# A change to a kernel

A Trainium2 kernel in raw Bass. Each change is traced through the code before it is run; then its result is given, and at the end why.

## The inputs

The reference program's inputs, by name, type and shape:

~~~text
x: float32 [16, 256, 128]
ctx_768: float32 [16, 64, 96]
L0_attn_Wqkv: float32 [384, 128]
L0_attn_Wout: float32 [128, 128]
L0_attn_bout: float32 [128]
L0_xattn_Wq: float32 [128, 128]
L0_xattn_Wk: float32 [96, 128]
L0_xattn_Wv: float32 [96, 128]
L0_xattn_Wo: float32 [128, 128]
L0_xattn_bo: float32 [128]
L0_ffn_gate_w: float32 [64, 128]
L0_ffn_gate_b: float32 [64]
L0_ffn_w1: float32 [64, 88, 128]
L0_ffn_w2: float32 [64, 128, 88]
L0_ffn_w3: float32 [64, 88, 128]
L0_ffn_ws1: float32 [176, 128]
L0_ffn_ws2: float32 [128, 176]
L0_ffn_ws3: float32 [176, 128]
L1_attn_W_qkv: float32 [128, 3072]
L1_attn_b_qkv: float32 [3072]
L1_attn_W_out: float32 [1024, 128]
L1_attn_b_out: float32 [128]
L1_xattn_Wq: float32 [128, 1024]
L1_xattn_Wk: float32 [96, 1024]
L1_xattn_Wv: float32 [96, 1024]
L1_xattn_Wo: float32 [1024, 128]
L1_xattn_bo: float32 [128]
L1_ffn_router_prob: float32 [4, 256, 4]
L1_ffn_norm_w: float32 [128]
L1_ffn_norm_b: float32 [128]
L1_ffn_q_w: float32 [128, 128]
L1_ffn_q_b: float32 [128]
L1_ffn_k_w: float32 [128, 128]
L1_ffn_k_b: float32 [128]
L1_ffn_v_w: float32 [128, 128]
L1_ffn_v_b: float32 [128]
L1_ffn_o_w: float32 [128, 128]
L1_ffn_o_b: float32 [128]
~~~

## The kernel

This version passes the check below. Parts that the changes do not touch are left out, as marked.

~~~python
import numpy as np
import concourse.bass as bass
from concourse import mybir
from contextlib import ExitStack
FP32 = mybir.dt.float32
BF16 = mybir.dt.bfloat16
I32 = mybir.dt.int32
U32 = mybir.dt.uint32
ALU = mybir.AluOpType
ACT = mybir.ActivationFunctionType
AX = mybir.AxisListType
SEQS, T, D = 16, 256, 128
TOK = SEQS * T
CTX, DC = 64, 96
E, TOPK, CAP = 64, 6, 64
# ... lines 16 to 20 left out
AB = (0, 1)
# ... lines 22 to 26 left out
        self.big = dh == 64
        self.per = 32 // dh if not self.big else 0
        self.keys = CTX if ctx else T
L0 = Attn("L0", 16, 8, causal="inf", scale=8.0 ** -0.5)
L0X = Attn("L0X", 8, 16, ctx=True, scale=0.25)
L1 = Attn("L1", 16, 64, causal="add", scale=0.125)
L1X = Attn("L1X", 16, 64, ctx=True, scale=0.125)
L1F = Attn("L1F", 8, 16, scale=float(D) ** -0.5)
NESTED = [(e, D >> e) for e in range(4)]
S_STEPS = {L0: [(jp, kind) for jp in range(2) for kind in ("low", "high0", "high1")],
# ... lines 37 to 96 left out
    at = [n % len(stream) for n, stream in zip(aheads, streams)]
# ... lines 98 to 111 left out
    kind, a = step[0], step[1]
# ... lines 113 to 125 left out
    if kind in ("D", "L", "C", "CK", "RN", "RL", "Z", "Y") or kind == "W" and step[3]:
        return []
    return ["M"]
def tilings(step):
    kind, a = step[0], step[1]
    narrow = not isinstance(a, Attn) or not a.big
    if kind in ("C", "CK", "D", "L", "RN", "RL", "Z", "Y"):
        return ()
    if kind in ("S", "T") and a in (L0, L1):
        return ((32, 128), (32, 32)) if narrow else ((64, 128), (64, 64))
    if kind in ("S", "T") and a is L1X:
        return ((128, 128),)
    if kind == "T" or kind == "S" and a is L1F:
# ... lines 139 to 149 stand in the diff
    out, now = set(), None
    for step in 2 * [step for step, _ in steps]:
        own = tilings(step)
        if len(own) == 2:
# ... lines 154 to 157 left out
class Ledger:
    def __init__(self, tag, steps):
        self.use, self.per, self.ahead = {}, [0] * UNITS, dict(steps)
        self.last = [0] * UNITS
        rings = RINGS[tag]
        turn = {k: 0 for k in rings}
        for step, ahead in steps:
# ... lines 165 to 174 left out
def decoder_program(nc, inp, out):
    ctx = ExitStack()
    with ctx:
        def sb(name, shape, dt=FP32):
            return ctx.enter_context(nc.sbuf_tensor(name, shape, dt))
        def sem(name):
            return ctx.enter_context(nc.semaphore(name))
        def pair(name, shape, dt=FP32):
            return [sb(f"{name}{s}", shape, dt) for s in AB]
        flat = lambda t: t.rearrange("p a b -> p (a b)")
# ... lines 185 to 189 left out
        ident = sb("ident", [128, 128])
        ident_b = sb("ident_b", [128, 128], BF16)
        neg_ident = sb("neg_ident", [128, 128], BF16)
        ident_inf = sb("ident_inf", [128, 128], BF16)
        ident_add = sb("ident_add", [128, 128], BF16)
        tri_s = sb("tri_s", [128, 3, 128], BF16)
        tri_t = sb("tri_t", [128, 4, 128], BF16)
        sel_h = sb("sel_h", [128, 16, 128], BF16)
        head_mask = sb("head_mask", [128, 24])
        slot_mask = sb("slot_mask", [128, 6])
        ones_g = sb("ones_g", [128, 2, 4, 32])
        ones_x = sb("ones_x", [128, 4, 32])
# ... lines 202 to 208 stand in the diff
        wx_q = w_early[:, 128:256]
        wx_kv = w_early[0:DC, 256:512]
        gate_w = w_early[:, 512:576]
# ... lines 212 to 214 left out
        b0_o = sb("b0_o", [128, 128])
        bx_o = sb("bx_o", [128, 128])
        w_shared = sb("w_shared", [128, 4 * FI + 256])
# ... lines 218 to 254 left out
        kt = pair("kt", [128, 8, T])
# ... lines 256 to 259 left out
        kx_ab = sb("kx", [128, 2, 512])
        a_xb = [flat(t[:, 0:4, :]) for t in kb]
        xb = [t[:, 1, :] for t in qb]
        xt_x = [t[:, 0, :] for t in qt]
        shift_big = [flat(t[:, :, :]).bitcast(BF16) for t in ctx_rows]
        kxb = pair("kxb", [128, 8, CTX], BF16)
        vx = pair("vx", [128, 8, CTX])
        va = pair("va", [128, 768])
# ... lines 268 to 274 stand in the diff
        rpart = pair("rpart", [128, 128], BF16)
        rdiag = pair("rdiag", [128, 2, 128], BF16)
        rec = pair("rec", [128, 32])
        km = {L0: [t[:, 0:4, :] for t in kt], L1F: [kx_ab[:, s, :].rearrange("p (i k) -> p i k", i=2) for s in AB],
              L0X: [t[:, 4, 0:128].rearrange("p (i k) -> p i k", i=2) for t in kt]}
        kx0 = [t[:, 7, 0:CTX] for t in kt]
        x_sum = [t[:, 7, :].rearrange("p (t d) -> p t d", t=2) for t in kt]
        x_ffn = x3_in
        att0 = [t[:, 5, :].rearrange("p (t d) -> p t d", t=2) for t in kt]
        att0_t = [t[:, 6, :] for t in kt]
# ... lines 285 to 288 left out
        qb_x = [t[:, 1, :] for t in qb]
        prob_x = [t[:, 0, :].rearrange("p (j q) -> p j q", j=4) for t in v_big]
        heads_x = [t[:, 1, 0:512] for t in v_big]
# ... lines 292 to 298 stand in the diff
        stats = pair("stats", [128, 2, 6])
        moments = pair("moments", [128, 2, 2])
        rstd = pair("rstd", [128, 4])
# ... lines 302 to 304 left out
        eps = sb("eps", [128, 4])
        power = sb("power", [128, 4])
        scale_v = sb("scale_v", [128, 4])
        warm = sb("warm", [128, 1])
        own_head = sb("own_head", [128, 16])
        by_layer = lambda own, cross: {a: cross if a is L0X else own for a in (L0, L0X, L1, L1X, L1F)}
        att = {L0: att0, L0X: att_x, L1F: att_f}
# ... lines 312 to 318 stand in the diff
        r_exp = [t[:, 0:128].rearrange("p (t e) -> p t e", t=2) for t in r_part]
        r_sel = [t[:, 128:260].rearrange("p (t e) -> p t e", t=2) for t in r_part]
# ... lines 321 to 327 stand in the diff
        token_key = x3_in[1][:, :, :].rearrange("p t d -> p (t d)")
        halves = [slice(E * s, E * s + E) for s in AB]
        zeros = kx_ab[:, :, :].rearrange("p a b -> p (a b)")
# ... lines 331 to 338 left out
        fold_k = [flat(t).bitcast(FP32) for t in (qb[0][:, 2:8, :], qb[1][:, 2:8, :], kb[0][:, 4:8, :])]
# ... lines 340 to 351 left out
        class Sync:
            def __init__(self, tag):
                n = lambda name: [sem(f"{tag}_{name}{s}") for s in AB]
                self.full = [sem(f"{tag}_full{b}") for b in range(UNITS)]
                self.free = [sem(f"{tag}_free{b}") for b in range(UNITS)]
# ... lines 357 to 397 left out
        def carry_wait(eng):
            eng.sem_inc(passed, 1)
# ... lines 400 to 403 left out
        class View:
# ... lines 405 to 408 left out
            def unit_at(self, step, i, extra):
                b, n = ledger[self.tag].use[step, i]
                per = ledger[self.tag].per[b]
# ... lines 412 to 420 left out
            def bank(self, step, i=0):
                return psum[:, UNIT_BANK[ledger[self.tag].use[step, i][0]], :]
            def pair(self, step, i=0):
                b = UNIT_BANK[ledger[self.tag].use[step, i][0]]
                return psum[:, b:b + 2, :]
            def full(self, step, i=0):
                return self.y.full[ledger[self.tag].use[step, i][0]]
            def free(self, step, i=0):
                return self.y.free[ledger[self.tag].use[step, i][0]]
# ... lines 430 to 449 left out
            def narrow(self, a, s):
# ... lines 451 to 480 left out
        def tensor_step(pe, v, step):
            kind, a, s = step[0], step[1], step[2]
            y, mm = v.y, nc.tensor.matmul
            if kind == "XT":
# ... lines 485 to 491 left out
                src, bank = x_source(v.tag, a, s), v.bank(step)
                for t in range(2):
                    last = nc.tensor.transpose(bank[:, t * 128:(t + 1) * 128], src[:, t, :], ident[:, :])
                last.then_inc(v.full(step), 1)
            elif kind == "Q":
# ... lines 497 to 511 left out
                last.then_inc(v.full(step), 1)
            elif kind == "K":
# ... lines 514 to 526 left out
                last.then_inc(v.full(step), 1)
            elif kind == "V":
# ... lines 529 to 543 left out
                last.then_inc(v.full(step), 1)
            elif kind == "S":
                which, banks = S_STEPS[a][step[3]], v.pair(step)
                if step[3] == 0:
                    pe.wait_ge(y.q16[s], v.q_cast(a, s))
                    if a is L0X:
                        pe.wait_ge(y.k_masked[s], v.narrow(a, s))
# ... lines 551 to 556 left out
                turned = step in turned_steps[v.tag]
                if turned:
                    carry_wait(pe)
# ... lines 560 to 582 left out
                else:
                    jp, part = which
# ... lines 585 to 611 left out
                last.then_inc(v.full(step), 1)
            elif kind == "N":
                bank = v.bank(step)
                pe.wait_ge(*v.drained(("S", a, s, len(S_STEPS[a]) - 1)))
# ... lines 616 to 618 left out
                if a is L1:
                    for j in range(2):
                        for t in range(2):
                            last = mm(bank[:, 256 * j + 128 * t:256 * j + 128 * t + 128], peak_w[s][:, 1 - t, j, :],
                                      neg_ident[:, :], start=True, stop=True)
                elif a is L1X:
                    for t in range(2):
                        last = mm(bank[:, t * 128:(t + 1) * 128], peak_w[s][:, t, 0, :], neg_ident[:, :],
# ... lines 627 to 635 stand in the diff
                if g == 0 and (a is not L1 or step[4] == 0):
                    pe.wait_ge(*v.drained(("N", a, s, 0)))
                    if not a.big:
                        pe.wait_ge(y.k_masked[s], v.narrow(a, s))
# ... lines 640 to 642 left out
                banks = v.pair(step)
                turned = step in turned_steps[v.tag]
                if turned and a is L1:
                    carry_wait(pe)
                if a is L1:
# ... lines 648 to 668 left out
                    last.then_inc(v.full(step), 1)
                elif a is L1X:
                    chunks = [(4 * g + 2 * gg + x, banks[:, gg, 256 * x:256 * x + 256], x) for gg in range(2) for x in range(2)]
                    for c, cols, x in chunks:
                        both = flat(sel_h[:, 2 * c:2 * c + 2, :])[:, CTX:CTX + 128]
                        mm(cols, both, shift_big[s], start=(x == 0), stop=False, skip_group_check=True)
                    for c, cols, x in chunks:
                        last = mm(cols, a_x[s][:, 128 * c:128 * c + 128], xt_x[s], start=False, stop=True,
                                  skip_group_check=True)
                    last.then_inc(v.full(step), 1)
                else:
                    pe.wait_ge(*v.may_fill(step, 1))
# ... lines 681 to 687 stand in the diff
                                      start=False, stop=True, skip_group_check=True)
                            if j % 2 == 1:
                                last.then_inc(v.full(step, j // 2), 1)
                    else:
                        if turned:
                            carry_wait(pe)
                        for masking in (False,) if a is L1F else (True, False) if turned else (False, True):
                            if masking:
                                for w in range(4):
                                    for j, (bank, _) in enumerate(quad):
                                        r = rows32(w ^ j)
                                        diagonal = bank[rows32(w)].rearrange("p (k q) -> p k q", k=2)[:, :, 0:128]
                                        last = mm(diagonal, ident_inf[r, r],
                                                  tri_t[r, j, :].unsqueeze(1).to_broadcast([32, 2, 128]),
                                                  start=turned, stop=not turned, skip_group_check=True)
                                        if w == 3 and j % 2 == 1 and not turned:
                                            last.then_inc(v.full(step, j // 2), 1)
                                continue
                            for j, (bank, r) in enumerate(quad):
                                if a is L0:
                                    cols, minus = bank[:, 0:384], shift_of[a][s][r, :]
# ... lines 709 to 715 stand in the diff
                                for j, (bank, r) in enumerate(quad):
                                    last = mm(bank[:, 256 * k:256 * k + 256 - q0],
                                              km[a][s][r, g, 128 * k:128 * k + 128], qt[s][r, 0, q0:256],
                                              start=False, stop=turned or a is L1F, skip_group_check=True)
                                    if (turned or a is L1F) and k == 1 and j % 2 == 1:
                                        last.then_inc(v.full(step, j // 2), 1)
            elif kind == "P":
# ... lines 723 to 729 left out
                values, turned = ("V", a, s, 3 if a is L1 else 0), step in turned_steps[v.tag]
                if g == 0 and a is not L1X:
                    pe.wait_ge(*v.drained(values))
                if a is L1:
                    slot = 4 * (g % 2)
                    o_fill, d_fill = (step, 1 if g == 0 else 0), (("P", a, s, 0), 0)
                    for summing in (True, False) if turned else (False, True):
                        if summing:
# ... lines 738 to 749 left out
                            if g == 3:
                                last.then_inc(v.full(*d_fill), 1)
                        else:
# ... lines 753 to 762 left out
                            last.then_inc(v.full(*o_fill), 1)
                elif a is L1X:
# ... lines 765 to 775 left out
                    if g == 1:
                        last.then_inc(v.full(*d_fill), 1)
                else:
# ... lines 779 to 801 left out
                    if g == ROUNDS_T[a] - 1:
                        last.then_inc(v.full(*fill), 1)
            elif kind == "A1":
# ... lines 805 to 811 left out
                last.then_inc(v.full(step), 1)
            elif kind == "A2":
# ... lines 814 to 819 left out
                last.then_inc(v.full(step), 1)
            elif kind == "B":
                i, banks = step[3], v.pair(step)
# ... lines 823 to 828 left out
                last.then_inc(v.full(step), 1)
            elif kind == "W":
# ... lines 831 to 859 left out
                last.then_inc(v.full(whole), 1)
            elif kind == "KA":
# ... lines 862 to 868 left out
                last.then_inc(v.full(step), 1)
            elif kind == "VW":
# ... lines 871 to 875 left out
                last.then_inc(v.full(step), 1)
            elif kind == "R1":
# ... lines 878 to 881 left out
                for t in range(2):
                    last = mm(bank[:, t * E:(t + 1) * E], v.tokens(s)[:, t * 128:(t + 1) * 128], gate_w[:, :],
                              start=True, stop=True)
                last.then_inc(v.full(step), 1)
            elif kind == "R2":
                pe.wait_ge(y.r_masked[s], v.once())
# ... lines 888 to 903 stand in the diff
            def leave_out(self, step):
                for i in range(len(fills(step))):
                    unit = ledger[self.v.tag].use[step, i][0]
# ... lines 907 to 909 left out
            def pass_on(self, unit):
                if self.count[unit]:
                    self.pe.wait_ge(*self.v.may_fill(*self.first[unit]))
                    self.pe.sem_inc(self.v.y.full[unit], self.count[unit])
                    self.pe.sem_inc(self.v.y.free[unit], self.count[unit])
# ... lines 915 to 918 left out
        def scalar_step(act, v, step):
            kind, a, s = step[0], step[1], step[2]
            y, copy = v.y, nc.scalar.copy
            if kind == "XT":
# ... lines 923 to 929 left out
                else:
                    if a is L1X:
                        copy(xb[s], bank[:, 0:256]).then_inc(y.q16[s], 1)
                    last = copy(v.tokens(s) if a == "R" else xt_x[s] if a is L1X else xt[s][:, :], bank[:, 0:256])
                last.then_inc(v.free(step), 1)
            elif kind == "Q":
# ... lines 936 to 947 left out
                last.then_inc(v.free(step), 1)
            elif kind == "K":
# ... lines 950 to 958 left out
                last.then_inc(v.free(step), 1)
            elif kind == "C":
# ... lines 961 to 968 left out
                if a is L0X:
                    copy(qb_x[s], qt_x[s]).then_inc(cast, 1)
                else:
                    copy(flat(qb[s][:, c, :]), flat(qt[s][:, c, :])).then_inc(cast, 1)
                if a is L0 or a is L1F:
                    act.wait_ge(y.k_masked[s], v.narrow(a, s))
                    copy(flat(kb[s][:, 0:a.per, :]), flat(km[a][s])).then_inc(y.k16[s], 1)
            elif kind == "V" and a not in (L1, L1F):
                bank = v.bank(step)
                act.wait_ge(*v.filled(step))
                if a is L0:
                    for t in range(2):
                        dst = va0[s][:, t, :, :].rearrange("p m (c d) -> p m c d", d=16)
                        last = copy(dst[:, :, 0:3:2, 0:8],
                                    bank[:, 128 * t:128 * t + 128].rearrange("p (m c d) -> p m c d", m=8, c=2))
                else:
                    for i in range(2):
                        src = bank[64 * i:64 * i + 64, 0:128].rearrange("p (j i d) -> p j i d", i=2, d=16)
                        last = copy(va_x[s][64 * i:64 * i + 64, :, 32 * i:32 * i + 16], src[:, :, i, :])
                last.then_inc(v.free(step), 1)
            elif kind == "N":
# ... lines 990 to 999 left out
                last.then_inc(v.free(step), 1)
            elif kind == "T":
# ... lines 1002 to 1008 left out
                for i in range(len(fills(step))):
                    act.wait_ge(*v.filled(step, i))
                    nc.scalar.activation(prob_of[a][s][:, slot + 2 * i:slot + 2 * i + 2, 0:n], v.pair(step, i)[:, :, 0:n], ACT.Exp,
                                         scale=a.scale).then_inc(v.free(step, i), 1)
            elif kind == "P":
                g = step[3]
                if a is L1:
                    fill = step, 1 if g == 0 else 0
                    act.wait_ge(*v.filled(*fill))
                    copy(flat(qt[s][:, 2 * g:2 * g + 2, :]), v.bank(*fill)).then_inc(v.free(*fill), 1)
                elif a is not L1X and g == ROUNDS_T[a] - 1:
                    fill = ("P", a, s, 0), 0
                    act.wait_ge(*v.filled(*fill))
                    copy(heads_of[a][s], v.bank(*fill)).then_inc(v.free(*fill), 1)
            elif kind == "A2":
                act.wait_ge(*v.filled(step))
                copy(att_t[a][s], v.bank(step)[:, 0:256]).then_inc(v.free(step), 1)
            elif kind == "KA":
# ... lines 1027 to 1029 left out
                copy(stages[step[3]].rearrange("p (s h k) -> p h s k", s=2, h=4),
                     v.bank(step).rearrange("p (h s k) -> p h s k", h=4, s=2)).then_inc(v.free(step), 1)
            elif kind == "VW":
# ... lines 1033 to 1035 left out
                copy(stages[2 * s + step[3]], v.bank(step)).then_inc(v.free(step), 1)
            elif kind == "R1":
                act.wait_ge(y.r_neg[s], v.once())
                for t in range(2):
                    last = nc.scalar.activation(r_exp[s][:, t, :], v.bank(step)[:, t * E:(t + 1) * E], ACT.Exp,
                                                bias=r_col[s][:, t:t + 1], accum_out=r_col[s][:, 2 + t:3 + t])
# ... lines 1042 to 1048 stand in the diff
                last = nc.vector.bn_stats(stats_of[which][s][:, t, :], src[:, t, :])
            last.then_inc(y.stats_ready[s], 1)
            dve.wait_ge(y.stats_ready[s], v.summed(which, s))
            carry_wait(dve)
            for t in range(2):
                last = nc.vector.bn_aggr(moments_of[which][s][:, t, :], stats_of[which][s][:, t, :])
            last.then_inc(y.moments_ready[s], 1)
        def layer_norm_apply(dve, v, s, which, src, dst):
            y = v.y
            if which is L1X:
                dve.wait_ge(y.rstd_ready[s], v.summed(which, s))
# ... lines 1060 to 1063 left out
            else:
                dve.wait_ge(y.rstd_ready[s], v.summed(which, s))
# ... lines 1066 to 1069 left out
        def vector_step(dve, v, step):
            kind, a, s = step[0], step[1], step[2]
            y, tt = v.y, nc.vector.tensor_tensor
            if kind == "C":
                if a is L1:
# ... lines 1075 to 1077 left out
                    nc.vector.tensor_copy(flat(kb[s][:, c, :]), flat(kt[s][:, c, :])).then_inc(cast, 1)
                elif a is L0 or a is L1F:
# ... lines 1080 to 1082 left out
                    tt(km[a][s], qt[s][:, 1, :].unsqueeze(1).to_broadcast([128, n, T]),
                       mine.unsqueeze(2).to_broadcast([128, n, T]), ALU.mult).then_inc(y.k_masked[s], 1)
            elif kind == "CK":
# ... lines 1086 to 1088 left out
                else:
# ... lines 1090 to 1093 left out
                    tt(km[a][s], k1.to_broadcast([128, 2, CTX]),
                       slot_mask[:, 4:6].unsqueeze(2).to_broadcast([128, 2, CTX]), ALU.mult).then_inc(y.k_masked[s], 1)
            elif kind == "V" and a in (L1, L1F):
                i, bank = step[3], v.bank(step)
                dve.wait_ge(*v.filled(step))
                if a is L1:
                    t, half = i // 2, i % 2
                    last = tt(v_big[s][:, t, 512 * half:512 * half + 512], bank[:, :],
                              b1_v[:, 512 * half:512 * half + 512], ALU.add)
                else:
                    for t in range(2):
                        last = tt(va_f[s][:, t, :, 0:16], bank[:, t * 128:(t + 1) * 128].rearrange("p (h d) -> p h d", h=8),
# ... lines 1106 to 1112 stand in the diff
                    src = banks.rearrange("p u (n k) -> p u n k", n=2)
# ... lines 1114 to 1131 stand in the diff
                fill = ("P", a, s, 0), 0
                dve.wait_ge(*v.filled(*fill))
                r, part = rsum[s][:, :], rpart[s][:, :]
                split = nc.vector.scalar_tensor_tensor
                nc.vector.reciprocal(r, v.bank(*fill)[:, 0:128]).then_inc(v.free(*fill), 1)
                dve.wait_ge(*v.drained(*fill))
                for i in range(2):
                    n = 3 * LAYERS["p3"].index(a) + 2 * i
                    nc.vector.tensor_copy(part, r).then_inc(y.r_split[s], 1)
                    dve.wait_ge(y.r_split[s], v.at(6, n + 1))
                    if i == 0:
                        split(r, part, part_cols[:, 0:1], r, ALU.mult, ALU.add).then_inc(y.r_split[s], 1)
# ... lines 1144 to 1148 left out
            elif kind == "B":
# ... lines 1150 to 1156 left out
                tt(unit, unit, flat(v.pair(step)), ALU.mult).then_inc(v.free(step), 1)
            elif kind == "A1":
# ... lines 1159 to 1161 left out
                dst = att[a][s].rearrange("p t (h d) -> p (t h) d", d=a.dh)
                nc.vector.reciprocal(rec_of[a][s][:, 0:n], by_head[:, :, a.dh]).then_inc(y.rec_ready[s], 1)
                dve.wait_ge(y.rec_ready[s], v.divided(a, s))
                tt(dst, by_head[:, :, 0:a.dh], rec_of[a][s][:, 0:n].unsqueeze(2).to_broadcast([128, n, a.dh]),
                   ALU.mult).then_inc(v.free(step), 1)
            elif kind == "W" and (step[3] or not a.big):
# ... lines 1168 to 1170 left out
                tt(summed_of[a][s], v.bank(step)[:, 0:256].rearrange("p (t d) -> p t d", t=2), res_of[a][s],
                   ALU.add).then_inc(v.free(step), 1)
                dve.wait_ge(*v.drained(step))
                layer_norm_sums(dve, v, s, a, summed_of[a][s])
            elif kind == "L":
# ... lines 1176 to 1187 left out
                else:
                    if a is L0 and not v.first():
                        dve.wait_ge(*v.before().drained(("XT", L0X, s, 0)))
                        dve.wait_ge(y.res_ready[s], v.before().attn(L0X, s))
# ... lines 1192 to 1199 left out
            elif kind == "RN":
# ... lines 1201 to 1203 left out
                def linked(ins):
# ... lines 1205 to 1207 left out
                    carry_wait(dve)
# ... lines 1209 to 1215 left out
                linked(tt(r_sel[s][:, :, 0:E], xs[s][:, :, D:XW], gate_b[:, :].unsqueeze(1).to_broadcast([128, 2, E]),
                          ALU.add))
                for t in range(2):
                    last = nc.vector.max(r_top[s][:, t, :], r_sel[s][:, t, 0:E])
                linked(last)
                linked(nc.vector.memset(r_top[s][:, :, TOPK:8], BIG))
# ... lines 1222 to 1228 stand in the diff
                new = key_list[rows, CAP:CAP + T]
                dve.wait_ge(y.sorted, v.at(2 * ROUNDS, 1))
                dve.wait_ge(y.key_moved[s], v.once())
                dve.wait_ge(zeroed, 24 * 16)
                tt(new, v.bank(step)[rows, 0:256], token_key[rows, :], ALU.add).then_inc(v.free(step), 1)
                dve.wait_ge(*v.drained(step))
                tt(new, new, r_maskt[s][rows, :], ALU.mult).then_inc(y.r_keyed[s], 1)
                nc.vector.tensor_scalar(token_key[rows, :], token_key[rows, :], -16.0 * T, None, ALU.add).then_inc(
                    y.key_moved[s], 1)
            elif kind == "RL":
# ... lines 1239 to 1241 left out
                for r in (2 * step[3], 2 * step[3] + 1):
                    cur, nxt = (key_list, key_list_next)[::1 if r % 2 == 0 else -1]
                    top = greatest[:, 8 * r:8 * r + 8]
                    if r == 0:
                        carry_wait(dve)
                    nc.vector.max(top, cur).then_inc(y.sorted, 1)
                    dve.wait_ge(y.sorted, v.at(2 * ROUNDS, 2 * r + 2))
                    carry_wait(dve)
# ... lines 1250 to 1255 left out
                    carry_wait(dve)
# ... lines 1257 to 1262 left out
            elif kind == "Y":
                dve.wait_ge(y.f_link[s], v.at(3, 1))
                dve.wait_ge(y.x_in[s], v.at(16, 16))
                tt(x_ffn[s][:, :, :], x_sum[s], x3_in[s][:, :, :], ALU.add).then_inc(y.f_link[s], 1)
# ... lines 1267 to 1271 left out
                carry_wait(dve)
# ... lines 1273 to 1275 left out
        def pool_step(pool, v, step):
# ... lines 1277 to 1285 left out
            if kind == "W" and (step[3] or not a.big):
                which = a
                pool.wait_ge(y.moments_ready[s], v.summed(which, s))
                n = 4 if a is L1X else 2
                if a is L1X:
                    nc.gpsimd.tensor_tensor(rstd_of[which][s][:, 2:4], moments_of[which][s][:, :, 1], scale_v[:, 0:2], ALU.mult).then_inc(
# ... lines 1292 to 1294 left out
                nc.gpsimd.tensor_tensor(rstd_of[which][s][:, 0:2], moments_of[which][s][:, :, 1], eps[:, 0:2], ALU.add).then_inc(
                    y.eps_added[s], 1)
                pool.wait_ge(y.eps_added[s], v.summed(which, s))
                nc.gpsimd.tensor_tensor(rstd_of[which][s][:, 0:n], rstd_of[which][s][:, 0:n], power[:, 0:n], ALU.pow).then_inc(
                    y.rstd_ready[s], 1)
            if kind == "Q" and step[3] == 0 or (kind, a) == ("XT", L1X):
# ... lines 1301 to 1306 left out
                src = x_in[s] if a is L0 else x_ffn[s][:, :, :] if a is L1 else x_tok[s][:, :, :]
# ... lines 1308 to 1310 left out
                if a is L1F:
                    add(res_of[a][s], src, bias, ALU.add).then_inc(y.once_added[s], 1)
                    pool.wait_ge(y.once_added[s], v.once())
                    bias = res_of[a][s]
                add(res_of[a][s], src, bias, ALU.add).then_inc(y.res_ready[s], 1)
# ... lines 1316 to 1322 left out
        def load_fold_context(sp, it):
            sp.dma_start(ctx_f[:, :, :], inp["ctxT2"][bass.ds(2 * it, 2), :, 0:CTX].rearrange("s d k -> d s k")).then_inc(
# ... lines 1325 to 1327 left out
        def load_fold_v(sp, seq, s):
            sp.dma_start(flat(vw_x[s]), vd[bass.ds(seq * D, D), :]).then_inc(p3.fold_in[s], 16)
# ... lines 1330 to 1335 left out
        def transfer_step(sp, v, step, more):
# ... lines 1337 to 1339 left out
            if kind == "V" and a in (L0, L0X) and more:
                sp.wait_ge(*v.drained(step))
                if a is L0:
                    sp.wait_ge(y.res_ready[s], v.attn(L0, s))
# ... lines 1344 to 1356 left out
            elif kind == "W" and a is L1X and step[3] == 1 and more:
                sp.wait_ge(*v.drained(("W", a, s, 0)))
                load_fold_a(sp, seq + 2, s)
                load_fold_v(sp, seq + 2, s)
            elif kind == "RN":
                sp.wait_ge(y.r_masked[s], v.once())
# ... lines 1363 to 1371 left out
            elif kind == "L" and a is L1F:
                sp.wait_ge(y.x_ready[s], v.normed(L1F, s))
# ... lines 1374 to 1390 left out
        both = summed[0][0:E, 0, :]
# ... lines 1392 to 1448 left out
        def experts_tensor(pe):
            mm = nc.tensor.matmul
            for b in range(UNITS):
                pe.wait_ge(p1.free[b], ITERS * ledger["p1"].per[b] + ledger["p1"].last[b] + 1)
            for step in expert_steps():
# ... lines 1454 to 1510 left out
                elif kind == "DOWN":
                    part = 2 * c + step[2]
                    if step[2] == 0:
                        pe.wait_ge(w2_in[c % 2], 16 * (c // 2) + 16)
                    if part:
                        pe.wait_ge(e_y_ready, part)
# ... lines 1517 to 1524 left out
        def experts_scalar(act):
            for step in expert_steps():
# ... lines 1527 to 1530 left out
                elif kind == "F2":
                    act.wait_ge(f_z_full, c + 1)
                    nc.scalar.copy(tokens_t[c], psum[:, Z_BANK, 0:256]).then_inc(f_z_out, 1)
# ... lines 1534 to 1545 left out
        def prepare_tables(part):
            ms, cp, ts, fused = nc.vector.memset, nc.vector.tensor_copy, nc.vector.tensor_scalar, nc.vector.scalar_tensor_tensor
# ... lines 1548 to 1569 left out
        def experts_vector(dve):
            ts, fused, tt = nc.vector.tensor_scalar, nc.vector.scalar_tensor_tensor, nc.vector.tensor_tensor
# ... lines 1572 to 1576 left out
            for step in expert_steps():
# ... lines 1578 to 1625 left out
                elif kind == "DOWN":
# ... lines 1627 to 1629 left out
                    tt(e_y[c][:, n, :], psum[:, Y_BANK, :].rearrange("p (n d) -> p n d", n=4),
                       score[c][:, n].unsqueeze(2).to_broadcast([128, 4, D]), ALU.mult).then_inc(e_y_ready, 1)
# ... lines 1632 to 1653 left out
        def experts_transfers(sp):
# ... lines 1655 to 1661 left out
            for dst, name in late3:
                sp.dma_start(dst, dram(name)).then_inc(weights_in, 16)
# ... lines 1664 to 1721 left out
        def tables_tensor(pe):
            pe.wait_ge(w13_in, 16 * len(raws))
            for b in (4, 5):
                pe.wait_ge(p1.free[b], ledger["p1"].per[b] + 1)
# ... lines 1726 to 1756 left out
        def _(sp):
# ... lines 1758 to 1763 left out
            for dst, name in consts:
                sp.dma_start(dst, dram(name)).then_inc(consts_in, 16)
            for s in AB:
                load_context(sp, p1, s, s)
            for dst, name in loads1:
                sp.dma_start(dst, dram(name)).then_inc(weights1_in, 16)
            load_fold_context(sp, 0)
            sp.wait_ge(cleared, 1)
            for dst, name in raws:
                sp.dma_start(dst, dram(name)).then_inc(w13_in, 16)
            for dst, name in small3:
                sp.dma_start(dst, dram(name)).then_inc(weights_in, 16)
# ... lines 1776 to 1826 left out
        def _(act):
            for dst, src in moved:
                act.dma_start(dst, src).then_inc(consts_in, 16)
# ... lines 1830 to 1837 left out
        def _(dve):
            for y in (p1, p3):
                for b in range(UNITS):
                    dve.sem_inc(y.free[b], 1)
            dve.sem_inc(p1.sorted, 1)
            ms, cp, ts = nc.vector.memset, nc.vector.tensor_copy, nc.vector.tensor_scalar
# ... lines 1844 to 1851 stand in the diff
            dve.wait_ge(columns_set, 1)
            for s in AB:
                ms(va0[s][:, :, :, 8:9], 1.0)
                ms(va0[s][:, :, :, 40:41], 1.0)
                for i in range(2):
                    last = ms(va_x[s][64 * i:64 * i + 64, :, 32 * i + 16:32 * i + 17], 1.0)
# ... lines 1858 to 1861 left out
            nc.vector.tensor_reduce(slot_mask[:, 4:6], head_mask[:, 16:24].rearrange("p (j i) -> p i j", i=2), axis=AX.X,
                                    op=ALU.add)
            ts(ident_inf[:, :], ident[:, :], 1.0e28, None, ALU.mult)
# ... lines 1865 to 1870 stand in the diff
            run_phase(dve, "p1", vector_step)
            experts_vector(dve)
# ... lines 1873 to 1878 stand in the diff
            dve.wait_ge(weights_in, 16 * N3)
            dve.wait_ge(f_z_full, SEQS)
            ms(w_shared[:, 4 * FI:512], 0.0)
            ms(va_f[1], 1.0).then_inc(p3_ready, 1)
            run_phase(dve, "p3", vector_step)
        @block.gpsimd
        def _(pool):
# ... lines 1886 to 1893 left out
                nc.gpsimd.memset(shift[s][:, :, :], 0.0)
                nc.gpsimd.memset(rdiag[s][:, :, :], 0.0)
            copy = nc.gpsimd.tensor_copy
# ... lines 1897 to 1903 stand in the diff
            experts_pool(pool)
            pool.wait_ge(p3_ready, 1)
            for p in range(4):
                pool.wait_ge(f_stored[p], 16 * len(F_STORES[p]))
            run_phase(pool, "p3", pool_step)
def constants():
# ... lines 1910 to 1923 left out
    row, part = p[:, None, None] % 64, p[:, None, None] % 32 // 8
# ... lines 1925 to 1968 left out
~~~

## The check

Each version is built for the chip and then run in the instruction-level simulator with its race detector on. The run must end, and the outputs must be finite and agree with the reference within bounds. A version can fail by a data race, a semaphore race, a deadlock, NaN or inf, wrong values, a read of memory that it has not written, or a refusal by the build. The simulator fills memory that was never written with NaN and refuses most reads of bytes that still belong to an earlier tile.

## Change 1, to the kernel above

~~~diff
--- before.py
+++ after.py
@@ -139,11 +139,7 @@
         return ((32, 128),)
     if kind == "P":
         return {L1: ((128, 64), (128, 32)), L0X: ((128, 64),)}.get(a, ((128, 32),))
-    if kind == "N" and narrow:
-        return ((128, 32),)
-    if kind == "R3":
-        return ((64, 64),)
-    if kind in ("R2", "VW") or (kind, a) == ("W", L1F):
+    if kind == "VW" or (kind, a) == ("W", L1F):
         return ((128, 64),)
     return ((128, 128),)
 def turned(steps):
@@ -202,7 +198,7 @@
         spread_b = sb("spread_b", [128, 8, 128], BF16)
         part_cols = sb("part_cols", [128, 2])
         upper = sb("upper", [128, 64])
-        upper_b = sb("upper_b", [128, 64], BF16)
+        upper_b = sb("upper_b", [128, 128], BF16)
         w0_qkv = sb("w0_qkv", [128, 384])
         w_early = sb("w_early", [128, 640])
         w0_o = w_early[:, 0:128]
@@ -268,7 +264,6 @@
         va0 = [t[:, :].rearrange("p (k m c) -> p k m c", k=2, m=8) for t in va]
         va_x = [t[:, 0:4, :].rearrange("p a b -> p (a b)").rearrange("p (j c) -> p j c", j=4) for t in vx]
         va_f = [t[:, 0:512].rearrange("p (k h c) -> p k h c", k=2, h=8) for t in va]
-        peak = pair("peak", [128, 2, 32], BF16)
         shift = pair("shift", [128, 2, T], BF16)
         shift_n = pair("shift_n", [128, 384], BF16)
         rsum = pair("rsum", [128, 128])
@@ -292,7 +287,6 @@
         summed_x = [t[:, 1, 512:768].rearrange("p (t d) -> p t d", t=2) for t in v_big]
         res_x = [t[:, 1, 768:1024].rearrange("p (t d) -> p t d", t=2) for t in v_big]
         shift_x = [t[:, :].bitcast(BF16) for t in rsum]
-        peak_x = [t[:, 0:64].rearrange("p (t c) -> p t c", t=2) for t in rpart]
         rec_x = [t[:, 64:128].bitcast(FP32) for t in rpart]
         att_x = [t[:, :, :] for t in x_norm]
         att_x_t = [t[:, 4:8, :].rearrange("p a k -> p (a k)") for t in vx]
@@ -312,7 +306,10 @@
         att_t = {L0: att0_t, L0X: att_x_t, L1F: att_f_t}
         prob_of, heads_of = by_layer(prob, prob_x), by_layer(heads_out, heads_x)
         summed_of, res_of = by_layer([t[:, :, :] for t in summed], summed_x), by_layer([t[:, :, :] for t in x_res], res_x)
-        shift_of, peak_of = by_layer(shift_n, shift_x), by_layer([t[:, :, :] for t in peak], peak_x)
+        shift_of = by_layer(shift_n, shift_x)
+        by_group = lambda t: t.bitcast(BF16).rearrange("p (t j h) -> p t j h", t=2, j=4)
+        peak_of = {L0: [by_group(t[:, 4, 128:256]) for t in kt], L0X: [by_group(t[:, 7, 64:192]) for t in kt],
+                   L1F: [by_group(t[:, 512:640]) for t in va]}
         rec_of = by_layer(rec, rec_x)
         stats_of, moments_of, rstd_of = by_layer(stats, stats_f), by_layer(moments, moments_f), by_layer(rstd, rstd_f)
         r_part = [flat(t[:, 5:8, :]) for t in qt]
@@ -321,7 +318,7 @@
         r_rep = [t[:, 260:392].rearrange("p (t e) -> p t e", t=2) for t in r_part]
         r_top = [t[:, 392:408].rearrange("p (t e) -> p t e", t=2) for t in r_part]
         r_col = [t[:, 408:414] for t in r_part]
-        r_mask = [t[:, 416:480].bitcast(BF16).rearrange("p (t e) -> p t e", t=2) for t in r_part]
+        r_mask = [t[:, 608:736].bitcast(BF16).rearrange("p (t u e) -> p t u e", t=2, u=2) for t in r_part]
         r_maskt = [t[:, 480:608].bitcast(BF16) for t in r_part]
         tokens_t = [flat(x3_in[0][:, :, :])] + [w_late[:, E * FI + T * n:E * FI + T * n + T] for n in range(11)]
         tokens_t += [t[:, :] for t in xt_nested] + [flat(t[:, :, :]) for t in x_out]
@@ -627,9 +624,8 @@
                                   start=True, stop=True)
                 else:
                     for n, t in enumerate((0, 1, 1) if a is L0 else (0, 1)):
-                        for r in range(0, 128, 32):
-                            last = mm(bank[r:r + 32, n * 128:(n + 1) * 128], peak_of[a][s][:, t, :], neg_ident[:, :],
-                                      start=True, stop=True)
+                        last = mm(bank[:, n * 128:(n + 1) * 128], flat(peak_of[a][s][:, t, :, :]), neg_ident[:, :],
+                                  start=True, stop=True)
                 last.then_inc(v.full(step), 1)
             elif kind == "T":
                 g = step[3]
@@ -681,7 +677,7 @@
                     quad = [(v.pair(step, j // 2)[:, j % 2, :], slice(32 * j, 32 * j + 32)) for j in range(4)]
                     if a is L0X:
                         for j, (bank, r) in enumerate(quad):
-                            both = flat(sel_h[r, 2 * j:2 * j + 2, :])[:, CTX:CTX + 128]
+                            both = flat(sel_h[r, 0:2, :])[:, CTX:CTX + 128]
                             mm(bank[:, 0:256], both, shift_of[a][s][r, 0:256], start=True, stop=False, skip_group_check=True)
                         for j, (bank, r) in enumerate(quad):
                             last = mm(bank[:, 0:256], flat(km[a][s][r]), qt_x[s][r, :],
@@ -709,7 +705,7 @@
                                 else:
                                     cols = bank.rearrange("p (k q) -> p k q", k=2)
                                     minus = shift_of[a][s][r, 0:256].unsqueeze(1).to_broadcast([32, 2, 256])
-                                mm(cols, sel_h[r, a.per * j + g, :], minus, start=not turned, stop=False,
+                                mm(cols, sel_h[r, g, :], minus, start=not turned, stop=False,
                                    skip_group_check=True)
                             for k in range(2):
                                 q0 = k * tri_queries(a)
@@ -888,16 +884,14 @@
                 pe.wait_ge(*v.may_fill(step))
                 bank = v.bank(step)
                 for t in range(2):
-                    last = mm(bank[halves[s], t * 128:(t + 1) * 128], r_mask[s][:, t, :], ident_b[:, :],
+                    last = mm(bank[:, t * 128:(t + 1) * 128], flat(r_mask[s][:, t, :, :]), ident_b[:, :],
                               start=True, stop=True)
                 last.then_inc(v.full(step), 1)
             elif kind == "R3":
                 if not v.follows(step, ("R2", "R", s, 0)):
                     pe.wait_ge(*v.drained(("R2", "R", s, 0)))
                 pe.wait_ge(*v.may_fill(step))
-                carry_wait(pe)
-                mm(v.bank(step)[halves[s], 0:256], upper_b[halves[s], :], r_maskt[s][halves[s], :],
-                   start=True, stop=True).then_inc(v.full(step), 1)
+                mm(v.bank(step)[:, 0:256], upper_b[:, :], r_maskt[s], start=True, stop=True).then_inc(v.full(step), 1)
         class Absent:
             def __init__(self, pe, v):
                 self.pe, self.v, self.first, self.count = pe, v, {}, [0] * UNITS
@@ -1042,7 +1036,7 @@
                 last.then_inc(v.free(step), 1)
             elif kind == "R2":
                 act.wait_ge(*v.filled(step))
-                copy(r_maskt[s][halves[s], :], v.bank(step)[halves[s], 0:256]).then_inc(v.free(step), 1)
+                copy(r_maskt[s], v.bank(step)[:, 0:256]).then_inc(v.free(step), 1)
         def layer_norm_sums(dve, v, s, which, src):
             y = v.y
             for t in range(2):
@@ -1106,7 +1100,7 @@
                                   bf_v[:, :].rearrange("p (h d) -> p h d", h=8), ALU.add)
                 last.then_inc(v.free(step), 1)
             elif kind == "S":
-                which, banks, pk = S_STEPS[a][step[3]], v.pair(step), peak_of[a][s]
+                which, banks, pk = S_STEPS[a][step[3]], v.pair(step), None if a.big else peak_of[a][s]
                 dve.wait_ge(*v.filled(step))
                 if a is L1:
                     dst = peak_w[s][:, :, which % 2, which // 2:which // 2 + 65:64].rearrange("p n u -> p u n")
@@ -1114,18 +1108,19 @@
                 elif a is L1X:
                     dst, src = peak_w[s][:, :, 0, 8 * which:8 * which + 8], banks.rearrange("p t (h k) -> p t h k", h=8)
                 elif a is L0X:
-                    dst, src = pk[:, :, 0:8], banks.rearrange("p t (h k) -> p t h k", h=8)
+                    dst = pk[:, :, :, 0:2].rearrange("p t j i -> p (t j) i")
+                    src = banks.rearrange("p t (j i k) -> p (t j) i k", j=4, i=2)
                 else:
                     jp, part = which
                     if a is L1F:
-                        dst = pk[:, part, 4 * jp:4 * jp + 4].rearrange("p (j i) -> p j i", j=2)
+                        dst = pk[:, part, 2 * jp:2 * jp + 2, 0:2]
                         src = banks.rearrange("p j (i k) -> p j i k", i=2)
                     elif part == "low":
-                        dst = pk[:, 0, 8 * jp:8 * jp + 8].rearrange("p (j i) -> p j i", j=2)
+                        dst = pk[:, 0, 2 * jp:2 * jp + 2, 0:4]
                         src = banks.rearrange("p j (i k) -> p j i k", i=4)
                     else:
                         i0 = 0 if part == "high0" else 2
-                        dst = pk[:, 1, 8 * jp:8 * jp + 8].rearrange("p (j i) -> p j i", j=2)[:, :, i0:i0 + 2]
+                        dst = pk[:, 1, 2 * jp:2 * jp + 2, i0:i0 + 2]
                         src = banks.rearrange("p j (i k) -> p j i k", i=2)
                 nc.vector.tensor_reduce(dst, src, axis=AX.X, op=ALU.max).then_inc(v.free(step), 1)
             elif kind == "D":
@@ -1222,7 +1217,8 @@
                 for t in range(2):
                     last = nc.vector.match_replace(r_rep[s][:, t, :], r_top[s][:, t, :], r_sel[s][:, t, :], -BIG)
                 linked(last)
-                tt(r_mask[s][:, :, :], r_rep[s][:, :, 0:E], r_sel[s][:, :, 0:E], ALU.not_equal).then_inc(y.r_masked[s], 1)
+                twice = lambda t: t[:, :, 0:E].unsqueeze(2).to_broadcast([128, 2, 2, E])
+                tt(r_mask[s], twice(r_rep[s]), twice(r_sel[s]), ALU.not_equal).then_inc(y.r_masked[s], 1)
             elif kind == "R3":
                 dve.wait_ge(*v.filled(step))
                 rows = halves[s]
@@ -1844,8 +1840,8 @@
             for s in AB:
                 ms(va0[s], 0.0)
                 ms(va_x[s], 0.0)
-                ms(peak[s][:, :, :], 0.0)
-                last = ms(peak_x[s], 0.0)
+                ms(peak_of[L0][s], 0.0)
+                last = ms(peak_of[L0X][s], 0.0)
             last.then_inc(columns_set, 1)
             for s in AB:
                 ms(r_sel[s], BIG)
@@ -1865,6 +1861,8 @@
             ts(tri_s[:, 0, :], tri[:, 0:128], -250.0, None, ALU.mult)
             ts(tri_s[:, 1:3, :], tri_x[:, 1:3, 0:128], -250.0, None, ALU.mult)
             ts(neg_ident[:, :], ident[:, :], -1.0, None, ALU.mult)
+            ms(upper_b[64:128, :], 0.0)
+            cp(upper_b[0:64, :].rearrange("p (u e) -> p u e", u=2), upper[0:64, :].unsqueeze(1).to_broadcast([64, 2, E]))
             ts(tri_t[:, 0, :], tri[:, 128:256], -250.0, None, ALU.mult)
             ts(tri_t[:, 1:4, :], tri_x[:, 1:4, 128:256], -250.0, None, ALU.mult).then_inc(masks_made, 1)
             dve.wait_ge(masks_made, 1)
@@ -1873,6 +1871,8 @@
             ms(w_shared[:, 0:4 * FI], 0.0)
             dve.wait_ge(f_z_full, SEQS - 1)
             ms(va_f[0], 1.0)
+            for s in AB:
+                ms(peak_of[L1F][s], 0.0)
             dve.wait_ge(f_stored[2], 16 * len(F_STORES[2]))
             for s in AB:
                 ms(xt_nested[s][:, :], 0.0)
@@ -1897,7 +1897,6 @@
             pool.wait_ge(consts_in, 16 * (len(consts) + len(moved)))
             copy(sel_h[:, :, :], own_head[:, :].unsqueeze(2).to_broadcast([128, 16, 128]))
             copy(ident_b[:, :], ident[:, :])
-            copy(upper_b[:, :], upper[:, :])
             copy(spread_b[:, :, :], stage).then_inc(tables_ready, 1)
             pool.wait_ge(weights1_in, 16 * len(loads1))
             run_phase(pool, "p1", pool_step)
~~~

### Trace

1. The diff, hunk by hunk.
- `tilings`: narrow "N", "R2" and "R3" become (128,128); "VW" and ("W", L1F) stay (128,64).
- `upper_b` grows from [128,64] to [128,128] BF16.
- The `peak` pair and `peak_x` (in `rpart`) go. `peak_of` now lies in `kt[:,4,128:256]` (L0), `kt[:,7,64:192]` (L0X) and `va[:,512:640]` (L1F).
- `r_mask` moves to columns 608:736 of `r_part`, shape [128,2,2,64].
- N: one 128-wide matmul replaces four 32-row ones. T: the `sel_h` index becomes `0:2` or `g`.
- R2 and R3: full 128 rows, and R3's `carry_wait(pe)` goes. The ACT copy in R2 takes 128 rows.
- DVE S: new destinations. RN: broadcast compare. Start-up: memsets of the new peaks, and `upper_b` built on DVE instead of Pool. Before p3: memset of `peak_of[L1F]`.

2. Sizes. `kt[:,4,128:256]` is 128 fp32, so 256 bf16 = 2·4·32, which fits `by_group`. `kt[:,7,64:192]` and `va[:,512:640]` are the same size. `r_part` is `flat(t[:,5:8,:])`, 768 columns; 736 fits, and 128 fp32 give 2·2·64 bf16. `upper_b` adds 128 bytes per partition, while two `peak` tensors of 128 bytes each go. No space question.

3. Do the printed aliases collide? `km[L0X]` is `kt[:,4,0:128]`, below 128. `kx0` is `kt[:,7,0:64]`, below 64. `att0` and `att0_t` are kt rows 5 and 6. `km[L0]` is rows 0:4. `x_sum` covers all of kt row 7, but its printed reader is Y, with `x_ffn` feeding L1's residual in p3; L0X's peak looks like a p1 object. In `r_part`, `r_maskt` ends at 608, where the new `r_mask` begins. `va_f` ends at 512. Lines 285 to 288 and 302 to 304, which may hold further views (`att_f`, `stats_f`, `qt_x`), are left out, so those stay open.

4. Head arithmetic, L0: dh 8, `per` 4, 16 heads. For jp=1 "low", dst is `pk[:,0,2:4,0:4]`, [128,2,4]; src is [128,2,4,128]. Bank j' of the pair is group j=2+j', head 4j+i, so it lands at column 32j+i. "high0" fills i 0:2 and "high1" 2:4. L1F: `per` 2, dst `pk[:,part,2jp:2jp+2,0:2]`, again 32j+i. L0X: dst `p (t j) i` has t step 128 and j step 32, so 4·32=128 merges; src j step is 2·64=128 and t step 512, which merges too. Shapes are [128,8,2] and [128,8,2,64].

5. N then T. The stationary operand is `flat(peak_of[a][s][:,t,:,:])`, [128,128]; the moving one is `neg_ident`. Output row 32j+h is minus the peak of group j, local head h. Formerly each 32-row block held all heads and T picked row `per*j+g` of its block with `sel_h[r, per*j+g]`, so `own_head` marks p%32==n in every block for the indices used. T now picks row g with `sel_h[r, g, :]`. For j=3, g=2 in L0: formerly local row 14, now local row 2, both head 14. L0X takes `sel_h[r,0:2]`, columns 64:192: 64 for i=0, 64 for i=1. Values agree.

6. Pads. Columns h≥per of each group are also read by N, and NaN there would survive a zero selector. `ms(peak_of[L0][s],0.0)` and the L0X memset precede `columns_set`, on which DVE waits before going on; `ms(peak_of[L1F][s],0.0)` precedes p3. The reductions never touch pads. Could something rewrite the pads during p1? No printed line does. `va0` spans all 768 columns of `va` in p1, which is why L1F's memset comes later.

7. R2/R3. RN writes `r_mask[t,u,e]` from two operands with u stepped by 0: three free dimensions each, which is what the Trainium skill gives a two-tensor VectorE instruction. R2 uses [128,128] stationary `flat(r_mask[s][:,t,:,:])`; output rows 0:64 and 64:128 both hold the mask transposed. ACT copies all 128 rows. R3 contracts 128 rows: `upper_b` rows 0:64 are [U|U] and rows 64:128 zero, so each output half is U.T times the mask. DVE reads `rows = halves[s]`, correct for s=0 and s=1. The zero rows meet finite mask rows, since the copy fills them.

8. Does anything still order `upper_b`? Pool's copy, covered by `tables_ready`, is gone. DVE's memset and copy hit disjoint partitions, stand before the `tri_t` op that increments `masks_made`, and DVE waits on `masks_made` before `run_phase`. R3 follows R2, whose chain runs from `r_masked`, a later DVE increment. `neg_ident` and `tri_s` sit in the same uncounted position, and the Trainium skill calls VectorE's queue strict FIFO. The load of `upper` is ordered for DVE only by a `consts_in` wait in left-out lines; `ident` and `tri`, read beside it, need the same load.

9. Removed `carry_wait(pe)` in R3. What data wait went with it? The data wait is either `drained(("R2",...))` or, through `follows`, the retained `may_fill`. Both precede the matmul. L1X's T likewise issues a constant stationary operand with a produced moving one, with no carry. Nothing printed shows R3 needing it at full array size. All R2 and R3 outputs are now one full-array tile, so no two row tiles share a bank there.

10. The pre-p3 memset. After `dve.wait_ge(f_z_full, SEQS - 1)` come `ms(va_f[0],1.0)` and then `ms(peak_of[L1F][s],0.0)` for both s. `va_f[1]` is filled with 1.0 only after `f_z_full` reaches SEQS. So chunk 15 reads something in `va[1]` still. Does it reach columns 512:640? `tokens_t[c]` is 256 wide, so a gathered chunk of two 128-wide blocks needs 256 columns; a wider row of XW would need 384. The chunk buffers' definition is in left-out lines. A chunk inside 0:512 is safe; one above 512 would be a race with DVE. The printed lines do not decide it, and the wait on SEQS bears visibly on `va_f[1]`, columns 0:512, alone.

11. The p3 writes of `peak_of[L1F]` by `tensor_reduce` follow a wait on a PE fill, far behind the memset, with `p3_ready` and further waits between. That order holds. The N matmul waits on the last S drained, `v.drained(("S", a, s, len(S_STEPS[a]) - 1))`, so reads follow all peak writes.

12. Weighing. Values, shapes and operand rules close. The riskiest new access is the memset of `va[1][:,512:640]` before chunk 15 is finished; no printed line puts a chunk above column 512, but none closes it either. Second come hidden views in kt row 4 or 7, `qt` row 7 and `va` above 512. The forecast is a pass, with a data race as the alternative.

Verdict before the run: it passes the check (chance of passing: 63 in 100).

### Result

The version passed the check.

## Why change 1 passed

A near version failed with a data race:

~~~text
RaceCondition: Serialization hazard (Pool instruction with Q7 core 4 writing SBUF partitions 64-79 then Pool instruction with Q7 core 0 writing SBUF partitions 64-79): the earlier instruction is Pool instruction #17 and engine Pool is only synchronized with Pool instructions through #4 when the current instruction issues; two Q7 cores both reading, or both writing, the same 16 SBUF partitions at the same time can corrupt data and hang the Pool engine (seen on trn2 hardware). Make the Pool engine wait for the earlier instruction's completion before it issues the current one.
Earlier instruction:
[cut]
~~~

From that version to this one:

~~~diff
--- before.py
+++ after.py
@@ -1862,4 +1862,6 @@
             ts(tri_s[:, 1:3, :], tri_x[:, 1:3, 0:128], -250.0, None, ALU.mult)
             ts(neg_ident[:, :], ident[:, :], -1.0, None, ALU.mult)
+            ms(upper_b[64:128, :], 0.0)
+            cp(upper_b[0:64, :].rearrange("p (u e) -> p u e", u=2), upper[0:64, :].unsqueeze(1).to_broadcast([64, 2, E]))
             ts(tri_t[:, 0, :], tri[:, 128:256], -250.0, None, ALU.mult)
             ts(tri_t[:, 1:4, :], tri_x[:, 1:4, 128:256], -250.0, None, ALU.mult).then_inc(masks_made, 1)
@@ -1896,6 +1898,4 @@
             copy(sel_h[:, :, :], own_head[:, :].unsqueeze(2).to_broadcast([128, 16, 128]))
             copy(ident_b[:, :], ident[:, :])
-            nc.gpsimd.memset(upper_b[64:128, :], 0.0)
-            copy(upper_b[0:64, :].rearrange("p (u e) -> p u e", u=2), upper[0:64, :].unsqueeze(1).to_broadcast([64, 2, E]))
             copy(spread_b[:, :, :], stage).then_inc(tables_ready, 1)
             pool.wait_ge(weights1_in, 16 * len(loads1))
~~~

The easiest place to break was the construction of `upper_b` in two halves of 64 partitions. The near version did it on Pool: `nc.gpsimd.memset(upper_b[64:128, :], 0.0)` after `copy(ident_b[:, :], ident[:, :])`, with no wait between them.

The message reports core 4 writing partitions 64-79, then core 0 writing the same partitions. Q7 cores count from an operand's start partition. A 128-partition operand from 0 puts 64-79 on core 4; one starting at 64 puts them on core 0. The second party is therefore the memset, the only printed Pool write there that starts at 64. The earlier one, #17, is likely the `ident_b` copy, since the message is cut before naming it. Different tensors do not help, because the rule concerns partitions.

The rule comes from the message; the Trainium skill's GPSIMD page adds that consecutive Pool instructions are no barrier between cores.

Here `ms(upper_b[64:128, :], 0.0)` and the `cp` after it run on VectorE, which has no Q7 cores. The Pool copies left beside them, `sel_h`, `ident_b` and `spread_b`, start at partition 0. Both new VectorE writes precede the `tri_t` operation that increments `masks_made`; VectorE waits for that before `run_phase`, and R3 depends on the later `r_masked`.

The trace in hindsight. Step 8 decided it for this version: it places the `upper_b` writes on VectorE before `masks_made`. It noted that Pool's copy was gone, but no step asked what a half-partition Pool write would do.

Step 10 is false in "bears visibly on `va_f[1]`, columns 0:512, alone": the wait on `SEQS` also precedes `ms(w_shared[:, 4 * FI:512], 0.0)`.

Steps 3, 8 and 10 leaned on left-out lines and said so: hidden views, the `consts_in` wait, and the chunk buffers. For this simulated run the pass settles the doubts of step 3 on aliases, step 9 on the dropped `carry_wait(pe)`, and step 10 on the `va` memset; it shows no chip behaviour.

To carry over. When a table on Pool is built in partition ranges with different starts, count the Q7 cores from each start partition and look for a wait between neighbouring Pool instructions that put different cores on the same 16 partitions, even for different tensors.
